# A change to a kernel

A Trainium2 kernel in raw Bass. Each change is traced through the code before it is run; then its result is given, and at the end why.

## The inputs

The reference program's inputs, by name, type and shape:

~~~text
x: float32 [8, 32, 512, 512]
L0_conv_finsler_params: float32 [32, 6]
L1_conv_w_ck: float32 [1, 32]
L1_conv_b_ck: float32 [1]
L1_conv_w_cq: float32 [32, 32]
L1_conv_b_cq: float32 [32]
L1_conv_w_sk: float32 [32, 32]
L1_conv_b_sk: float32 [32]
L1_conv_w_sq: float32 [32, 32]
L1_conv_b_sq: float32 [32]
L1_conv_w_f: float32 [32, 64]
L1_conv_b_f: float32 [32]
~~~

## The kernel

This version passes the check below. Parts that the changes do not touch are left out, as marked.

~~~python
from contextlib import ExitStack
import numpy as np
import concourse.bass as bass
from concourse import mybir
ALU = mybir.AluOpType
ACT = mybir.ActivationFunctionType
F32 = mybir.dt.float32
BF16 = mybir.dt.bfloat16
I32 = mybir.dt.int32
AX_X = mybir.AxisListType.X
RMAX = bass.bass_isa.ReduceOp.max
B, C, H, W = 8, 32, 512, 512
HW = H * W
P = 128
PAIRS = B // 2
R = 5
KS = 2 * R + 1
TAPS = KS * KS - 1
QUARTERS = 4
BANDS = P // (2 * QUARTERS)
TR, TC = H // BANDS, W // QUARTERS
HR, HC = TR + 2 * R, TC + 2 * R
BLK = TR * TC
XLEN = HR * HC + 12
CENTRE = R * HC + R
GC = 16
EPS = 1e-5
NEG = -1e30
ALPHA = 0.65
E_EXP = 2.0 * ALPHA / (2.0 * ALPHA - 1.0)
NU = (2.0 * ALPHA - 1.0) * (2.0 * ALPHA) ** (-E_EXP)
FIRST = 8
FIXED = 16
COUNT_AT = 9
GRP = 8
NEAR = 5
GROUPS = (TAPS - FIXED) // GRP
BETA = 8.0
OFFS = 24.0
KCAP = 16.5
AT = 4096
CH = 1024
NCH = AT // CH
LOADS = 16 * 4 * QUARTERS
STORES = 16 * 2 * QUARTERS
BW = 32
MT = AT // BW
QB = TAPS // QUARTERS
CONSTS = 2 + 5 * 4 + 2 * 4 + 3 * 4 + 2
_W = dict(ident=P, same=P, qfold=P, bd=P, img=2, fold=32, sel=8 * P, iota=TAPS, radial=TAPS, offq=QB)
# ... lines 51 to 54 left out
NCONST = _at
# ... lines 56 to 58 left out
    def put(name, a):
        c[:, CO[name][0]:CO[name][1]] = a
# ... lines 61 to 82 left out
def build(nc, x, fp, w_ck, b_ck, w_cq, b_cq, w_sk, b_sk, w_sq, b_sq, w_f, b_f, cst_d, basis_d, tie_d, out):
    x1_d = nc.dram_tensor("x1_scratch", [B, C, H, W], F32, kind="Internal").ap()
    ktab_d = nc.dram_tensor("ktab_scratch", [C, 2 * TAPS], F32, kind="Internal").ap()
    otab_d = nc.dram_tensor("otab_scratch", [C, TAPS], I32, kind="Internal").ap()
    with ExitStack() as ctx:
        def sb(name, shape, dt=F32):
            return ctx.enter_context(nc.sbuf_tensor(name, shape, dt))
        def sem(name):
            return ctx.enter_context(nc.semaphore(name))
# ... lines 92 to 96 left out
        at = [sb(f"att{s}", [P, AT]) for s in range(2)]
# ... lines 98 to 128 left out
        wv, wa, wb = (sb(n, [P, P]) for n in ("wv", "wa", "wb"))
# ... lines 130 to 132 left out
        def carve(rows, n):
            nonlocal carved
            carved += n
            return gxf[0:rows, carved - n:carved]
# ... lines 137 to 139 left out
        krow_o, orow_o = carve(32, 2 * TAPS), carve(32, TAPS).bitcast(I32)
        col = sb("col", [P, 24])
# ... lines 142 to 147 left out
        def cc(i):
            return col[:, i:i + 1]
        def const(name):
            return cst[:, CO[name][0]:CO[name][1]]
        ident = const("ident")
        sel = const("sel").rearrange("p (k m) -> p k m", k=8)
        ps_mix = ctx.enter_context(nc.psum_tensor("ps_mix", [P, CH], F32))
        ps_y = ctx.enter_context(nc.psum_tensor("ps_y", [P, CH], F32))
        ps_g = ctx.enter_context(nc.psum_tensor("ps_g", [P, CH], F32))
        ps_col = ctx.enter_context(nc.psum_tensor("ps_col", [P, 512], F32))
        ps_t = ctx.enter_context(nc.psum_tensor("ps_t", [P, 512], F32))
        small = ps_t[:, P:512]
        const_in = sem("const_in")
        tie_in = sem("tie_in")
        filled = sem("filled")
        tabs_out = sem("tabs_out")
        x_in = [sem(f"x_in{s}") for s in range(2)]
        row_in = [sem(f"row_in{s}") for s in range(2)]
# ... lines 166 to 188 left out
        ps_step = sem("ps_step")
# ... lines 190 to 194 left out
        y_out = sem("y_out")
# ... lines 196 to 202 left out
        to_act = sem("to_act")
        to_pool = sem("to_pool")
        pe_small = sem("pe_small")
        act_small = sem("act_small")
        dve_small = sem("dve_small")
        passed = sem("passed")
        tabs_small = sem("tabs_small")
        block = ctx.enter_context(nc.Block())
        def loop(eng, count, body, hook=None):
            if hook is not None:
                body(0, 0, hook)
                body(0, 1)
            with eng.Fori(0 if hook is None else 1, count // 2) as i:
                for u in range(2):
                    body(i, u)
        def own_wait(eng, semaphore, value):
            eng.wait_ge(semaphore, value)
            eng.sem_inc(passed, 1)
        def schedule():
            for g in range(PAIRS + 1):
                for blk in range(4):
                    yield g, blk
        def halo_loads(eng, g, c, s):
            X = xt[s][:, 0:HR * HC].rearrange("p (r c) -> p r c", c=HC)
            img = x.rearrange("b c h w -> c b h w")
            for q in range(QUARTERS):
# ... lines 229 to 236 left out
                for m in range(2):
                    base = src[0, m, TR - R:TR - R + HR, col0:col0 + n]
                    mid = bass.AP(base.tensor, base.offset, [[TR * W, BANDS - 2], [W, HR], [1, n]])
                    eng.dma_start(X[p0 + 2 + m:p0 + 30:2, :, lo:hi], mid).then_inc(x_in[s], 16)
                eng.dma_start(X[p0 + 30:p0 + 32, 0:TR + R, lo:hi],
                              src[0, :, H - TR - R:H, col0:col0 + n]).then_inc(x_in[s], 16)
        def stat_load(eng, g, c, dst, landed):
            base = x.rearrange("b c h w -> c b (h w)")[bass.ds(c, 1), 2 * g:2 * g + 2, 0:BLK]
            src = bass.AP(base.tensor, base.offset, [[BLK, HW // BLK], [C * HW, 2], [1, BLK]])
            eng.dma_start(dst[:, :], src).then_inc(landed, 16)
        from_one = (tap_done, sums_in, csum_out, csum_ready, xs_step, junk_w, mix_out, y_out, z_out, gx_ready, a_kept,
                    g_ready, x1_st[0], x1_st[1], out_st[0], out_st[1])
        def tile_of(a, b, t):
            base = a[b].rearrange("c h w -> c (h w)")[:, bass.ds(t * AT, AT)]
            return bass.AP(base.tensor, base.offset, [[HW // QUARTERS, QUARTERS], [HW, C], [1, AT]])
        @block.sync
        def _(sp):
            for s in from_one:
                sp.sem_inc(s, 1)
            sp.dma_start(cst[:, :], cst_d).then_inc(const_in, 16)
            sp.dma_start(basis[:, :], basis_d).then_inc(const_in, 16)
            for i, (w, lo) in enumerate(((w_sq, 0), (w_cq, 0), (w_f, 0), (w_f, 32), (w_sk, 0))):
                for q in range(QUARTERS):
                    sp.dma_start(wraw[:, i, 32 * q:32 * q + 32], w[:, lo:lo + 32]).then_inc(const_in, 16)
            with nc.allow_non_contiguous_dma("a few hundred elements, once"):
                for q in range(QUARTERS):
                    sp.dma_start(wckr[:, 32 * q:32 * q + 32], w_ck).then_inc(const_in, 16)
                    sp.dma_start(fpt[:, 32 * q:32 * q + 32], fp.rearrange("c k -> k c")).then_inc(const_in, 16)
                for i, b in enumerate((b_sq, b_cq, b_f)):
                    for q in range(4):
                        sp.dma_start(bcol[32 * q:32 * q + 32, i:i + 1],
                                     b.rearrange("(c a) -> c a", a=1)).then_inc(const_in, 16)
                sp.dma_start(bcol[:, 3:4], bass.AP(b_ck.tensor, b_ck.offset, [[0, P], [1, 1]])).then_inc(const_in, 16)
                sp.dma_start(bcol[0:32, 4:5], b_sk.rearrange("(c a) -> c a", a=1)).then_inc(const_in, 16)
            sp.dma_start(accf[:, 0:QB * TAPS], tie_d).then_inc(tie_in, 16)
            sp.wait_ge(tabs_small, 2)
            sp.dma_start(ktab_d, krow_o[:, :]).then_inc(tabs_out, 16)
            sp.dma_start(otab_d, orow_o[:, :]).then_inc(tabs_out, 16)
            def first_stat(i, u):
                sp.wait_ge(pre_free[u], i + 1)
                stat_load(sp, 0, 2 * i + u, pre[u], pre_in[u])
            loop(sp, C, first_stat)
            sp.wait_ge(tabs_out, 32)
            sp.wait_ge(filled, 4)
            for g, blk in schedule():
                img, phase = divmod(blk, 2)
                if g > 0 and blk == 0:
                    for s in range(2):
                        sp.wait_ge(x1_st[s], STORES * (C // 2) * g + 1)
                def attention_loads(i, u, g=g, blk=blk, img=img, phase=phase):
                    k = 2 * i + u
                    ls = ((g - 1) * 4 + blk) * 8 + k
                    stored = ((g - 1) * 2 + img) * 8 + (k if phase == 1 else 0)
                    for s in range(2):
                        sp.wait_ge(at_free[s], ls + 1)
                        sp.wait_ge(out_st[s], 16 * stored + 1)
                        sp.dma_start(at[s][:, :], tile_of(x1_d, 2 * (g - 1) + img, 2 * k + s)).then_inc(at_in[s], 16)
                def body(i, u, g=g, blk=blk):
                    if g == PAIRS:
                        attention_loads(i, u)
                        return
                    i2 = 4 * blk + i
                    c = 2 * i2 + u
                    sp.wait_ge(x_free[u], g * (C // 2) + i2 + 1)
                    krs = bass.AP(ktab_d.tensor, 0, [[2 * TAPS, C], [1, 2 * TAPS]])[bass.ds(c, 1), :]
                    sp.dma_start(krow[:, u, :], bass.AP(krs.tensor, krs.offset, [[0, P], [1, 2 * TAPS]])
                                 ).then_inc(row_in[u], 16)
                    sp.dma_start(orow[:, u, :], otab_d[bass.ds(c, 1), :]).then_inc(row_in[u], 16)
                    halo_loads(sp, g, c, u)
                    if g > 0:
                        attention_loads(i, u)
                    if g + 1 < PAIRS:
                        sp.wait_ge(pst_free, g * C + 2 * i2 + u + 1)
                        stat_load(sp, g + 1, 2 * i2 + u, pst, pst_in)
                loop(sp, 8, body)
        @block.gpsimd
        def _(pool):
            pool.memset(ones[:, :], 1.0).then_inc(filled, 1)
            pool.memset(xt[0][:, :], NEG).then_inc(filled, 1)
            pool.memset(xt[1][:, :], NEG).then_inc(filled, 1)
            pool.memset(cc(C_EK), -2.0 * OFFS).then_inc(filled, 1)
            to_pool_n = 0
            for g, blk in schedule():
                img, phase = divmod(blk, 2)
                if blk == 0 and g < PAIRS:
                    to_pool_n += 1
                    pool.wait_ge(to_pool, to_pool_n)
                def keys():
                    nonlocal to_pool_n
                    to_pool_n += 1
                    pool.wait_ge(to_pool, to_pool_n)
                    pool.tensor_tensor(wj[:, :, :], wsq.unsqueeze(1).to_broadcast([P, BW, P]),
                                       skr[:, :].unsqueeze(2).to_broadcast([P, BW, P]), ALU.mult).then_inc(wj_set, 1)
                def body(i, u, hook=None, g=g, blk=blk, img=img, phase=phase):
                    i2 = 4 * blk + i
                    n = g * C + 2 * i2 + u
                    c = 2 * i2 + u
                    if g < PAIRS:
                        own_wait(pool, cur_free[u], g * (C // 2) + i2 + 1)
                        pool.tensor_copy(cur[:, u, :], stat[:, bass.ds(c, 1), :].rearrange("p a k -> p (a k)")
                                         ).then_inc(cur_set, 1)
                        own_wait(pool, cur_set, n + 1)
                        pool.tensor_scalar(diag[:, u, :], ident, cur[:, u, 1:2], None, ALU.mult).then_inc(diag_set, 1)
                    if hook:
                        hook()
                    if g > 0:
                        k = 2 * i + u
                        ls = ((g - 1) * 4 + blk) * 8 + k
                        b = 2 * (g - 1) + img
                        if phase == 1:
                            kb = ((g - 1) * 2 + img) * 8 + k
                            own_wait(pool, g_ready, 8 * kb + 1)
                            pool.tensor_copy(selk[:, u, :], sel[:, bass.ds(k, 1), :].rearrange("p a m -> p (a m)")
                                             ).then_inc(selk_set, 1)
                    if g < PAIRS:
                        own_wait(pool, sums_in, n + 1 + 1)
                        pool.tensor_tensor(bnd[:, 0:2], ex[:, u, 0:4:2], ex[:, u, 1:4:2], ALU.add).then_inc(bnd_step, 1)
                        own_wait(pool, bnd_step, 4 * n + 1)
                        pool.tensor_scalar(bnd[:, 2:4], bnd[:, 0:2], 1e-37, 1.01, ALU.add, ALU.mult
                                           ).then_inc(bnd_step, 2)
                        own_wait(pool, bnd_step, 4 * n + 3)
                        pool.tensor_tensor(bnd[:, 0:1], bnd[:, 2:3], bnd[:, 3:4], ALU.mult).then_inc(bnd_step, 1)
                        own_wait(pool, counted, n + 1)
                        pool.partition_all_reduce(cntm[:, :], cntp[:, u:u + 1], P, RMAX).then_inc(cnt_step, 1)
                        own_wait(pool, cnt_step, 2 * n + 1)
                        pool.tensor_copy(cnt[:, u:u + 1], cntm[0:1, :]).then_inc(cnt_step, 1)
                    if g > 0 and phase == 0:
                        ka = ((g - 1) * 2 + img) * 8 + k
                        own_wait(pool, y_out, 8 * ls + 8 + 1)
                        pool.tensor_copy(atab[:, bass.ds(k, 1), :].rearrange("p a k -> p (a k)"), yacc[:, u, :]
                                         ).then_inc(a_kept, 1)
                loop(pool, 8, body, keys if g > 0 and phase == 0 else None)
        @block.scalar
        def _(act):
            A = nc.scalar.activation
# ... lines 372 to 376 left out
            act_in = 0
            def small_fn(out_, in_, fn, **kw):
                nonlocal act_in
                act_in += 1
                act.wait_ge(to_act, act_in)
                A(out_, in_, fn, **kw).then_inc(act_small, 1)
            act.wait_ge(pe_small, 1)
            A(kk[:, :], small[:, 0:TAPS], ACT.Exp, scale=-E_EXP).then_inc(act_small, 1)
            act.wait_ge(filled, 4)
            act_in += 1
            act.wait_ge(to_act, act_in)
            A(krow_o[:, TAPS:2 * TAPS], krow_o[:, TAPS:2 * TAPS], ACT.Exp, scale=BETA,
              bias=col[0:32, C_EK:C_EK + 1]).then_inc(tabs_small, 1)
            small_fn(cc(W_NORM), cc(W_NORM), ACT.Sqrt)
            def stat_tile(n, c, u, buf, landed, loads, freed):
                act.wait_ge(landed, 16 * loads)
                A(buf[:, :], buf[:, :], ACT.Identity, scale=-1.0 / BLK, accum_out=pacc[:, u, 1:2]
                  ).then_inc(ps_step, 1)
                act.wait_ge(ps_step, 3 * n + 1)
                A(buf[:, :], buf[:, :], ACT.Square, scale=-float(BLK), bias=pacc[:, u, 1:2],
                  accum_out=pacc[:, u, 2:3]).then_inc(ps_step, 1)
                own_wait(act, ps_step, 3 * n + 2)
                act.sem_inc(freed, 1)
                for f in range(2):
                    last = A(px[f][:, bass.ds(c, 1)], pacc[:, u, f + 1:f + 2], ACT.Identity)
                last.then_inc(ps_step, 1)
            loop(act, C, lambda i, u: stat_tile(2 * i + u, 2 * i + u, u, pre[u], pre_in[u], i + 1, pre_free[u]))
            act.wait_ge(ps_step, 3 * C)
            act.sem_inc(pst_free, 1)
            for g, blk in schedule():
                img, phase = divmod(blk, 2)
                if blk == 0 and g < PAIRS:
                    small_fn(st[:, 5, :], st[:, 4, :], ACT.Sqrt)
                    act_in += 1
                    act.wait_ge(to_act, act_in)
                def prepare(blk=blk, phase=phase):
                    nonlocal act_in
                    if blk == 0:
                        small_fn(st[:, 5, :], st[:, 4, :], ACT.Sqrt)
                    if phase == 1:
                        small_fn(cc(GATE), cc(REL), ACT.Tanh, scale=0.5)
                    act_in += 1
                    act.wait_ge(to_act, act_in)
                def body(i, u, hook=None, g=g, blk=blk, img=img, phase=phase):
                    i2 = 4 * blk + i
                    n = g * C + 2 * i2 + u
                    c = 2 * i2 + u
                    k = 2 * i + u
                    ls = ((g - 1) * 4 + blk) * 8 + k
                    def exp_sum(j, src, scale, bias, col_):
                        act.wait_ge(junk_w, 6 * n + j + 1)
                        ins = A(junk[:, 0:src.shape[1]], src, ACT.Exp, scale=cur[:, u, scale:scale + 1],
                                bias=cur[:, u, bias:bias + 1], accum_out=ex[:, u, col_:col_ + 1])
                        ins.then_inc(junk_w, 1)
                        return ins
                    def y_evac(e):
                        s = e // NCH
                        act.wait_ge(y_ready, 8 * ls + e + 1)
                        if phase == 0:
                            A(ps_y[:, :], ps_y[:, :], ACT.Square, bias=cc(BIASV),
                              accum_out=yacc[:, u, e:e + 1]).then_inc(y_out, 1)
                        else:
                            A(at[s][:, e % NCH * CH:(e % NCH + 1) * CH], ps_y[:, :], ACT.Identity,
                              bias=cc(BIASO)).then_inc(y_out, 1)
                    if g < PAIRS:
                        act.wait_ge(cur_set, n + 1)
                        act.wait_ge(x_in[u], LOADS * (g * (C // 2) + i2 + 1))
                        half = HR // 2 * HC
                        exp_sum(0, xt[u][:, 0:half], 3, 4, 0)
# ... lines 446 to 454 left out
                    if g > 0 and phase == 1:
                        for e in range(NCH):
                            y_evac(e)
                        act.wait_ge(y_out, 8 * ls + NCH + 1)
                        act.sem_inc(at_free[0], 1)
                        act.dma_start(tile_of(out, 2 * (g - 1) + img, 2 * k + 0), at[0][:, :]
                                      ).then_inc(out_st[0], 16)
                    if g > 0 and phase == 1:
                        for e in range(NCH, 2 * NCH):
                            y_evac(e)
                        act.wait_ge(y_out, 8 * ls + 2 * NCH + 1)
                        act.sem_inc(at_free[1], 1)
                        act.dma_start(tile_of(out, 2 * (g - 1) + img, 2 * k + 1), at[1][:, :]
                                      ).then_inc(out_st[1], 16)
                    if g > 0 and phase == 0:
                        ka = ((g - 1) * 2 + img) * 8 + k
                        act.wait_ge(a_kept, ka + 1)
                        for s in range(2):
                            act.wait_ge(z_ready, 2 * ka + s + 1)
                            A(gates[:, bass.ds((2 * k + s) * MT, MT)], ps_t[:, 0:MT], ACT.Tanh, scale=0.5,
                              bias=cc(BIASZ)).then_inc(z_out, 1)
                            for e in range(NCH * s, NCH * s + NCH):
                                y_evac(e)
                            act.wait_ge(y_out, 8 * ls + 4 * s + 4 + 1)
                            act.sem_inc(at_free[s], 1)
                    if g < PAIRS - 1:
                        stat_tile(n + C, c, u, pst, pst_in, n + 1, pst_free)
                    if g < PAIRS:
                        for e in range(NCH):
                            act.wait_ge(mix_ready, 4 * n + e + 1)
                            A(acc[u][:, e * CH:(e + 1) * CH], ps_mix[:, :], ACT.Identity, bias=cur[:, u, 2:3],
                              accum_out=xacc[:, u, e:e + 1]).then_inc(mix_out, 1)
                        act.wait_ge(mix_out, 4 * n + 4 + 1)
                        act.sem_inc(cur_free[u], 1)
# ... lines 489 to 494 left out
                        A(xacc[:, u, 0:4], xacc[:, u, 0:4],
                          ACT.Identity, scale=-1.0 / BLK, accum_out=xacc[:, u, 5:6]).then_inc(xs_step, 1)
                        act.wait_ge(xs_step, 4 * n + 1 + 1)
                        for j in range(2):
                            act.wait_ge(junk_w, 6 * n + 4 + j + 1)
                            A(junk[:, 0:BLK // 2], acc[u][:, j * BLK // 2:(j + 1) * BLK // 2], ACT.Square,
                              bias=xacc[:, u, 5:6], accum_out=xacc[:, u, j:j + 1]).then_inc(junk_w, 1)
                        act.wait_ge(junk_w, 6 * n + 6 + 1)
                        A(xacc[:, u, 0:2], xacc[:, u, 0:2], ACT.Identity, accum_out=xacc[:, u, 7:8]
                          ).then_inc(xs_step, 1)
                        own_wait(act, xs_step, 4 * n + 2 + 1)
                        for f in range(2):
                            A(p1[f][:, bass.ds(c, 1)], xacc[:, u, 5 + 2 * f:6 + 2 * f], ACT.Identity
                              ).then_inc(xs_step, 1)
                        own_wait(act, csum_ready, n + 1 + 1)
                        A(csum[:, bass.ds(c, 1), :].rearrange("p a k -> p (a k)"), ps_col[:, 0:2], ACT.Identity
                          ).then_inc(csum_out, 1)
                        act.sem_inc(acc_free[u], 1)
                loop(act, 8, body, prepare if g > 0 else None)
            for s in range(2):
                act.wait_ge(out_st[s], 16 * 8 * B + 1)
        @block.tensor
        def _(pe):
            M = nc.tensor.matmul
            for s in range(2):
                pe.sem_inc(x_free[s], 1)
            ins = 0
            def wait_operands():
                nonlocal ins
                ins += 1
                pe.wait_ge(to_pe, ins)
            def rep(a):
                return a.unsqueeze(1).to_broadcast([a.shape[0], QUARTERS, 32])
            pe.wait_ge(const_in, 16 * CONSTS)
            pe.wait_ge(filled, 1)
            M(small[:, 0:TAPS], fpt[:, :], basis[:, :], start=True, stop=True).then_inc(pe_small, 1)
            wait_operands()
# ... lines 532 to 541 left out
            M(small[0:32, 2:3], wraw[:, 4, 0:32], ones[0:32, 0:1], start=True, stop=True).then_inc(pe_small, 1)
            def stats():
                for _ in range(2):
                    wait_operands()
                    M(small[:, 0:C], const("same"), st[:, 0, :], start=True, stop=True).then_inc(pe_small, 1)
            for g, blk in schedule():
                img, phase = divmod(blk, 2)
                if blk == 0 and g < PAIRS:
                    stats()
                def prepare(blk=blk, img=img, phase=phase):
                    if blk == 0:
                        stats()
                        wait_operands()
                        for f in range(4):
                            last = M(small[:, 2 * f:2 * f + 2], tb4[:, f, :, :].rearrange("p q c -> p (q c)"), ident[:, 0:2], start=True, stop=True)
                        for m in range(2):
                            last = M(small[0:32, 32 * m + 32:32 * m + 64], csum[:, :, m], const("fold"), start=True, stop=True)
                        last.then_inc(pe_small, 1)
                    if phase == 0:
                        wait_operands()
                        M(small[:, 0:1], wv[:, :], cols[:, 0, img:img + 1], start=True, stop=True)
                        M(small[:, 1:2], wsq, cc(RM), start=True, stop=True).then_inc(pe_small, 1)
                        wait_operands()
                        M(small[:, 0:BW], ones[0:32, :], pp[:, :], start=True, stop=True).then_inc(pe_small, 1)
                        pe.wait_ge(wj_set, 2 * (g - 1) + img + 1)
                    if phase == 1:
                        wait_operands()
                        M(small[:, 0:1], const("qfold"), cc(ASUM), start=True, stop=True).then_inc(pe_small, 1)
                        wait_operands()
                        M(small[:, 0:1], wckp, cc(ZC), start=True, stop=True).then_inc(pe_small, 1)
                        wait_operands()
                        M(small[:, 0:1], wcq, cc(UC), start=True, stop=True)
                        M(small[:, 1:2], wck, cols[:, 3, img:img + 1], start=True, stop=True).then_inc(pe_small, 1)
                        wait_operands()
                        M(small[:, 0:1], wa[:, :], cols[:, 0, img:img + 1], start=True, stop=True
                          ).then_inc(pe_small, 1)
                def body(i, u, hook=None, g=g, blk=blk, img=img, phase=phase):
                    i2 = 4 * blk + i
                    n = g * C + 2 * i2 + u
                    k = 2 * i + u
                    ls = ((g - 1) * 4 + blk) * 8 + k
                    if hook:
                        hook()
                    if g > 0 and phase == 0:
                        ka = ((g - 1) * 2 + img) * 8 + k
                        for s in range(2):
                            pe.wait_ge(z_out, 2 * ka + s + 1)
                            pe.wait_ge(at_in[s], 16 * (ls + 1))
                            runs = at[s][:, :].rearrange("p (m j) -> p j m", j=BW)
                            for j in range(BW):
                                last = M(ps_t[:, 0:MT], wj[:, j, :], runs[:, j, :], start=(j == 0), stop=(j == BW - 1))
                            last.then_inc(z_ready, 1)
                            for e in range(NCH * s, NCH * s + NCH):
                                pe.wait_ge(y_out, 8 * ls + e + 1)
                                for h in range(2):
                                    lo = e % NCH * CH + 512 * h
                                    last = M(ps_y[:, 512 * h:512 * h + 512], wv[:, :], at[s][:, lo:lo + 512],
                                             start=True, stop=True)
                                last.then_inc(y_ready, 1)
                    if g > 0 and phase == 1:
                        kb = ((g - 1) * 2 + img) * 8 + k
                        def spread(e):
                            q = e // 2
                            pe.wait_ge(gx_ready, 8 * kb + e + 1)
                            for h in range(2):
                                lo = e % 2 * CH + 512 * h
                                last = M(ps_g[:, 512 * h:512 * h + 512], selk[32 * q:32 * q + 32, u, :],
                                         gates[32 * q:32 * q + 32, lo:lo + 512], start=True, stop=True)
                            last.then_inc(g_ready, 1)
                        pe.wait_ge(selk_set, kb + 1)
                        spread(0)
                        for e in range(2 * NCH):
                            if e % NCH == 0:
                                pe.wait_ge(at_in[e // NCH], 16 * (ls + 1))
                            if e + 1 < 2 * NCH:
                                spread(e + 1)
                            pe.wait_ge(y_out, 8 * ls + e + 1)
                            pe.wait_ge(gx_ready, 8 * kb + e + 1 + 1)
                            for h in range(2):
                                lo = e % NCH * CH + 512 * h
                                yh = ps_y[:, 512 * h:512 * h + 512]
                                M(yh, wa[:, :], at[e // NCH][:, lo:lo + 512], start=True, stop=False)
                                last = M(yh, wb[:, :], gx[:, e % 2, 512 * h:512 * h + 512], start=False, stop=True)
                            last.then_inc(y_ready, 1)
                    if g < PAIRS:
                        pe.wait_ge(diag_set, n + 1)
                        pe.wait_ge(tap_done, TAPS * (n + 1) + 1)
                        X = xt[u][:, 0:HR * HC].rearrange("p (r c) -> p r c", c=HC)
                        for e in range(NCH):
                            pe.wait_ge(mix_out, 4 * n + e + 1)
                            for h in range(2):
                                r0 = (e * CH + 512 * h) // TC
                                mh = ps_mix[:, 512 * h:512 * h + 512]
                                M(mh, ident, X[:, R + r0:R + r0 + 512 // TC, R:R + TC], start=True, stop=False)
                                last = M(mh, diag[:, u, :], acc[u][:, r0 * TC:r0 * TC + 512], start=False, stop=True)
                            last.then_inc(mix_ready, 1)
                        pe.wait_ge(mix_ready, 4 * n + 4)
                        pe.sem_inc(x_free[u], 1)
                        pe.wait_ge(csum_out, n + 1)
                        pe.wait_ge(mix_out, 4 * n + 4 + 1)
                        for r in range(TR):
                            last = M(ps_col[:, 0:2], acc[u][:, r * TC:(r + 1) * TC], const("img"),
                                     start=(r == 0), stop=(r == TR - 1))
                        last.then_inc(csum_ready, 1)
                loop(pe, 8, body, prepare if g > 0 else None)
        @block.vector
        def _(dve):
            V = nc.vector
            links = 0
            pe_n = 0
            act_n = 0
# ... lines 653 to 670 left out
            def tt(out_, a, b, op):
                link(V.tensor_tensor(out_, a, b, op))
            def stt(out_, a, s, b, o0, o1):
                link(V.scalar_tensor_tensor(out_, a, s, b, o0, o1))
# ... lines 675 to 733 left out
            link(V.reciprocal(cc(W_IDEN), cc(TMP)))
            def stats(nmean, sq):
                ts(st[:, 0, :], nmean[:, :], -float(BLK), None, ALU.mult)
                dve.sem_inc(to_pe, 1)
                from_pe()
                link(V.tensor_copy(st[:, 2, :], small[:, 0:C]))
                def grouped(out_, in_, scale, bias):
                    pair = in_.rearrange("p (g a) -> p g a", a=2)
                    tt(st[:, 5, 0:GC], pair[:, :, 0], pair[:, :, 1], ALU.add)
                    ts(out_.rearrange("p (g a) -> p g a", a=2), st[:, 5, 0:GC].unsqueeze(2).to_broadcast([P, GC, 2]),
                       scale, bias, ALU.mult, ALU.add)
                grouped(st[:, 1, :], st[:, 2, :], 0.5 / HW, 0.0)
                stt(st[:, 3, :], nmean[:, :], 1.0, st[:, 1, :], ALU.mult, ALU.add)
                stt(st[:, 4, :], st[:, 3, :], float(BLK), st[:, 3, :], ALU.mult, ALU.mult)
                tt(st[:, 0, :], st[:, 4, :], sq[:, :], ALU.add)
                dve.sem_inc(to_pe, 1)
                from_pe()
                link(V.tensor_copy(st[:, 7, :], small[:, 0:C]))
                grouped(st[:, 4, :], st[:, 7, :], 0.5 / HW, EPS)
                dve.sem_inc(to_act, 1)
                from_act()
                link(V.reciprocal(st[:, 6, :], st[:, 5, :]))
                tt(st[:, 6, :], st[:, 6, :], st[:, 4, :], ALU.mult)
                tt(st[:, 3, :], st[:, 6, :], st[:, 5, :], ALU.add)
                ts(st[:, 3, :], st[:, 3, :], 0.5, None, ALU.mult)
                link(V.reciprocal(st[:, 6, :], st[:, 3, :]))
            def prepare_pair():
                stats(px[0], px[1])
                link(V.tensor_copy(stat[:, :, 0], st[:, 3, :]))
                link(V.tensor_copy(stat[:, :, 1], st[:, 6, :]))
                stt(stat[:, :, 2], st[:, 1, :], -1.0, st[:, 6, :], ALU.mult, ALU.mult)
                ts(stat[:, :, 3], st[:, 6, :], BETA, None, ALU.mult)
                ts(stat[:, :, 4], stat[:, :, 2], BETA, -OFFS, ALU.mult, ALU.add)
                ts(stat[:, :, 5], st[:, 6, :], -BETA, None, ALU.mult)
                ts(stat[:, :, 6], stat[:, :, 2], -BETA, -OFFS, ALU.mult, ALU.add)
                ts(stat[:, :, 7], st[:, 6, :], 0.0, None, ALU.mult)
                dve.sem_inc(to_pool, 1)
                dve.sem_inc(to_act, 1)
# ... lines 772 to 785 left out
            def prepare_gates(img):
                m, r = cols[:, 0, img:img + 1], cols[:, 1, img:img + 1]
                ts(wv[:, :], ipw, r, None, ALU.mult)
                tt(cc(RM), r, m, ALU.mult)
                dve.sem_inc(to_pe, 1)
                from_pe()
                ts(cc(BIASV), small[:, 0:1], -1.0, None, ALU.mult)
                tt(cc(BIASZ), bcol[:, 0:1], small[:, 1:2], ALU.subtract)
                ts(cc(TMP), m, float(HW // BW), None, ALU.mult)
                tt(cc(WRC)[0:32], cc(WS_SUM)[0:32], r[0:32], ALU.mult)
                ts(pp[:, :], classes[:, img, :], cc(TMP)[0:32], cc(WRC)[0:32], ALU.subtract, ALU.mult)
                ts(cc(TMP)[0:32], bcol[0:32, 4:5], float(HW // BW), None, ALU.mult)
                ts(pp[:, :], pp[:, :], cc(TMP)[0:32], None, ALU.add)
                dve.sem_inc(to_pe, 1)
                from_pe()
                ts(skb[:, :], small[:, 0:BW], 1.0 / HW, None, ALU.mult)
                link(V.tensor_reduce(cc(SKSUM), skb[:, :], AX_X, ALU.add))
                ts(skr[:, :], skb[:, :], r, None, ALU.mult)
                dve.sem_inc(to_pool, 1)
                ts(cc(BIASZ), cc(BIASZ), cc(SKSUM), 0.5, ALU.mult, ALU.mult)
                dve.sem_inc(to_act, 1)
            def prepare_output(g, img):
                m, r = cols[:, 0, img:img + 1], cols[:, 1, img:img + 1]
                b2, sh = cols[:, 2, img:img + 1], cols[:, 3, img:img + 1]
                dve.wait_ge(a_kept, 8 * (2 * (g - 1) + img + 1) + 1)
                dve.wait_ge(y_out, 8 * (8 * (4 * (g - 1) + 2 * img + 1)) + 1)
                link(V.tensor_reduce(cc(ASUM), atab[:, :, :].rearrange("p a b -> p (a b)"), AX_X, ALU.add))
                dve.sem_inc(to_pe, 1)
                from_pe()
                tt(cc(ZC), small[:, 0:1], b2, ALU.subtract)
                ts(cc(ZC), cc(ZC), 0.5, None, ALU.mult)
                dve.sem_inc(to_pe, 1)
                from_pe()
                tt(cc(KP), small[:, 0:1], cc(W_IDEN), ALU.mult)
                stt(cc(UC), cc(KP), -0.5, cc(ZC), ALU.mult, ALU.add)
                tt(cc(UC), cc(UC), cc(W_IALPHA), ALU.mult)
                stt(cc(UC), sh, bcol[:, 3:4], cc(UC), ALU.mult, ALU.add)
                dve.sem_inc(to_pe, 1)
                from_pe()
                stt(cc(TMP), bcol[:, 3:4], float(HW), small[:, 1:2], ALU.mult, ALU.add)
                tt(cc(TMP), cc(TMP), bcol[:, 1:2], ALU.mult)
                tt(cc(REL), small[:, 0:1], cc(TMP), ALU.add)
                dve.sem_inc(to_act, 1)
                from_act()
                ts(cc(GATE), cc(GATE), -0.5, 0.5, ALU.mult, ALU.add)
                tt(cc(RG), cc(GATE), r, ALU.mult)
                ts(cc(R5), r, 0.5, None, ALU.mult)
                ts(wtmp, wf2, cc(R5), None, ALU.mult)
                stt(wa[:, :], wf1, cc(RG), wtmp, ALU.mult, ALU.add)
                tt(wa[:, :], wa[:, :], ident, ALU.add)
                ts(wb[:, :], wtmp, -1.0, None, ALU.mult)
                dve.sem_inc(to_pe, 1)
                from_pe()
                tt(cc(TMP), bcol[:, 2:3], m, ALU.add)
                tt(cc(BIASO), cc(TMP), small[:, 0:1], ALU.subtract)
                dve.sem_inc(to_act, 1)
            for g, blk in schedule():
                img, phase = divmod(blk, 2)
                if blk == 0 and g < PAIRS:
                    dve.wait_ge(ps_step, 3 * (g + 1) * C)
                    prepare_pair()
                def prepare(g=g, blk=blk, img=img, phase=phase):
                    if blk == 0:
                        dve.wait_ge(xs_step, 4 * g * C + 1)
                        dve.wait_ge(csum_out, g * C + 1)
                        prepare_attention()
                    if phase == 0:
                        prepare_gates(img)
                    else:
                        prepare_output(g, img)
                def body(i, u, hook=None, g=g, blk=blk, img=img, phase=phase):
                    i2 = 4 * blk + i
                    n = g * C + 2 * i2 + u
                    k = 2 * i + u
                    ls = ((g - 1) * 4 + blk) * 8 + k
                    kb = ((g - 1) * 2 + img) * 8 + k
                    def gate_chunk(e):
                        if e % NCH == 0:
                            dve.wait_ge(at_in[e // NCH], 16 * (ls + 1))
                        if e >= 2:
                            dve.wait_ge(y_ready, 8 * ls + e - 1)
                        dve.wait_ge(g_ready, 8 * kb + e + 1 + 1)
                        V.scalar_tensor_tensor(gx[:, e % 2, :], at[e // NCH][:, e % NCH * CH:(e % NCH + 1) * CH],
                                               cols[:, 0, img:img + 1], ps_g[:, :], ALU.subtract, ALU.mult
                                               ).then_inc(gx_ready, 1)
# ... lines 871 to 877 left out
                    def shifted(off):
                        return xt[u][:, bass.ds(off, TR * HC)].rearrange("p (r c) -> p r c", c=HC)[:, :, 0:TC]
                    def block_of(a):
                        return a[:, :].rearrange("p (r c) -> p r c", c=TC)
                    def offsets(t0, count):
                        return nc.values_load_multi_w_load_instructions(
                            orow[0:1, u, bass.ds(t0, count)], engines=[mybir.EngineType.DVE], min_val=0,
# ... lines 885 to 893 left out
                    for t in range(FIXED):
# ... lines 895 to 901 left out
                            dve.wait_ge(pen_set, n + 1)
                        dve.wait_ge(tap_done, TAPS * n + t + 1)
                        V.scalar_tensor_tensor(block_of(accf if t < FIRST else acc[u]), shifted(off[t]),
                                               pen[:, u, t:t + 1], in1, ALU.subtract, ALU.max).then_inc(tap_done, 1)
                        if hook and t == FIRST - 1:
                            hook()
                        if g > 0 and phase == 1 and t >= FIXED - 2 * NCH:
                            gate_chunk(t - (FIXED - 2 * NCH))
                        if t == COUNT_AT:
                            dve.wait_ge(bnd_step, 4 * n + 4)
                            V.tensor_scalar(flag[:, :], krow[:, u, TAPS:2 * TAPS], bnd[:, 0:1], 0.0, ALU.is_lt, ALU.add,
                                            accum_out=cntp[:, u:u + 1]).then_inc(counted, 1)
                    own_wait(dve, cnt_step, 2 * n + 2)
                    need = dve.value_load(cnt[0:1, u:u + 1], min_val=0, max_val=TAPS)
                    def tap_groups(lo, hi):
                        with dve.Fori(lo, hi) as grp:
                            t0 = FIXED + grp * GRP
                            with dve.If(t0 < need):
                                off = offsets(t0, GRP)
                                for j in range(GRP):
                                    def tap(j=j):
                                        dve.wait_ge(tap_done, TAPS * n + t0 + j + 1)
                                        V.scalar_tensor_tensor(
                                            block_of(acc[u]), shifted(off[j]), pen[:, u, bass.ds(t0 + j, 1)],
                                            block_of(acc[u]), ALU.subtract, ALU.max).then_inc(tap_done, 1)
                                    if j == 0:
                                        tap()
                                        continue
                                    with dve.If(t0 + j < need):
                                        tap()
                                    with dve.Else():
                                        dve.sem_inc(tap_done, 1)
                            with dve.Else():
                                dve.sem_inc(tap_done, GRP)
                    tap_groups(0, NEAR)
                    with dve.If(FIXED + NEAR * GRP < need):
                        tap_groups(NEAR, GROUPS)
                    with dve.Else():
                        dve.sem_inc(tap_done, (GROUPS - NEAR) * GRP)
                loop(dve, 8, body, prepare if g > 0 else None)
_INS = ["x", "L0_conv_finsler_params", "L1_conv_w_ck", "L1_conv_b_ck", "L1_conv_w_cq", "L1_conv_b_cq", "L1_conv_w_sk",
        "L1_conv_b_sk", "L1_conv_w_sq", "L1_conv_b_sq", "L1_conv_w_f", "L1_conv_b_f"]
def kernel(**inputs):
    import concourse.bacc as _bacc
    from concourse.bass_utils import run_bass_kernel_spmd as _run
    nc = _bacc.Bacc("TRN2", target_bir_lowering=False, num_devices=1)
    arrays, args = {}, []
    named = [(n, np.ascontiguousarray(inputs[n])) for n in _INS] + list(shape_constants().items())
    for name, a in named:
        arrays[f"in_{name}"] = a
        args.append(nc.dram_tensor(f"in_{name}", a.shape, mybir.dt.from_np(a.dtype), kind="ExternalInput").ap())
    args.append(nc.dram_tensor("out_0", (B, C, H, W), F32, kind="ExternalOutput").ap())
    build(nc, *args)
    r = _run(nc, [arrays], core_ids=[0])
    return r.results[0]["out_0"]
~~~

## The check

Each version is built for the chip and then run in the instruction-level simulator with its race detector on. The run must end, and the outputs must be finite and agree with the reference within bounds. A version can fail by a data race, a semaphore race, a deadlock, NaN or inf, wrong values, a read of memory that it has not written, or a refusal by the build. The simulator fills memory that was never written with NaN and refuses most reads of bytes that still belong to an earlier tile.

## Change 1, to the kernel above

~~~diff
--- before.py
+++ after.py
@@ -156,6 +156,8 @@
         ps_g = ctx.enter_context(nc.psum_tensor("ps_g", [P, CH], F32))
         ps_col = ctx.enter_context(nc.psum_tensor("ps_col", [P, 512], F32))
         ps_t = ctx.enter_context(nc.psum_tensor("ps_t", [P, 512], F32))
+        def y_bank(g, e):
+            return (ps_mix if g == PAIRS and e % 2 else ps_y), (2 if g == PAIRS else 1)
         small = ps_t[:, P:512]
         const_in = sem("const_in")
         tie_in = sem("tie_in")
@@ -208,13 +210,16 @@
         passed = sem("passed")
         tabs_small = sem("tabs_small")
         block = ctx.enter_context(nc.Block())
-        def loop(eng, count, body, hook=None):
+        def loop(eng, count, body, hook=None, late=None):
             if hook is not None:
                 body(0, 0, hook)
                 body(0, 1)
-            with eng.Fori(0 if hook is None else 1, count // 2) as i:
+            with eng.Fori(0 if hook is None else 1, count // 2 - (late is not None)) as i:
                 for u in range(2):
                     body(i, u)
+            if late is not None:
+                body(count // 2 - 1, 0)
+                body(count // 2 - 1, 1, late=late)
         def own_wait(eng, semaphore, value):
             eng.wait_ge(semaphore, value)
             eng.sem_inc(passed, 1)
@@ -269,13 +274,13 @@
                 sp.dma_start(bcol[:, 3:4], bass.AP(b_ck.tensor, b_ck.offset, [[0, P], [1, 1]])).then_inc(const_in, 16)
                 sp.dma_start(bcol[0:32, 4:5], b_sk.rearrange("(c a) -> c a", a=1)).then_inc(const_in, 16)
             sp.dma_start(accf[:, 0:QB * TAPS], tie_d).then_inc(tie_in, 16)
-            sp.wait_ge(tabs_small, 2)
-            sp.dma_start(ktab_d, krow_o[:, :]).then_inc(tabs_out, 16)
-            sp.dma_start(otab_d, orow_o[:, :]).then_inc(tabs_out, 16)
             def first_stat(i, u):
                 sp.wait_ge(pre_free[u], i + 1)
                 stat_load(sp, 0, 2 * i + u, pre[u], pre_in[u])
             loop(sp, C, first_stat)
+            sp.wait_ge(tabs_small, 2)
+            sp.dma_start(ktab_d, krow_o[:, :]).then_inc(tabs_out, 16)
+            sp.dma_start(otab_d, orow_o[:, :]).then_inc(tabs_out, 16)
             sp.wait_ge(tabs_out, 32)
             sp.wait_ge(filled, 4)
             for g, blk in schedule():
@@ -327,7 +332,7 @@
                     pool.wait_ge(to_pool, to_pool_n)
                     pool.tensor_tensor(wj[:, :, :], wsq.unsqueeze(1).to_broadcast([P, BW, P]),
                                        skr[:, :].unsqueeze(2).to_broadcast([P, BW, P]), ALU.mult).then_inc(wj_set, 1)
-                def body(i, u, hook=None, g=g, blk=blk, img=img, phase=phase):
+                def body(i, u, hook=None, late=None, g=g, blk=blk, img=img, phase=phase):
                     i2 = 4 * blk + i
                     n = g * C + 2 * i2 + u
                     c = 2 * i2 + u
@@ -382,12 +387,6 @@
                 A(out_, in_, fn, **kw).then_inc(act_small, 1)
             act.wait_ge(pe_small, 1)
             A(kk[:, :], small[:, 0:TAPS], ACT.Exp, scale=-E_EXP).then_inc(act_small, 1)
-            act.wait_ge(filled, 4)
-            act_in += 1
-            act.wait_ge(to_act, act_in)
-            A(krow_o[:, TAPS:2 * TAPS], krow_o[:, TAPS:2 * TAPS], ACT.Exp, scale=BETA,
-              bias=col[0:32, C_EK:C_EK + 1]).then_inc(tabs_small, 1)
-            small_fn(cc(W_NORM), cc(W_NORM), ACT.Sqrt)
             def stat_tile(n, c, u, buf, landed, loads, freed):
                 act.wait_ge(landed, 16 * loads)
                 A(buf[:, :], buf[:, :], ACT.Identity, scale=-1.0 / BLK, accum_out=pacc[:, u, 1:2]
@@ -403,12 +402,21 @@
             loop(act, C, lambda i, u: stat_tile(2 * i + u, 2 * i + u, u, pre[u], pre_in[u], i + 1, pre_free[u]))
             act.wait_ge(ps_step, 3 * C)
             act.sem_inc(pst_free, 1)
+            act.wait_ge(filled, 4)
+            act_in += 1
+            act.wait_ge(to_act, act_in)
+            A(krow_o[:, TAPS:2 * TAPS], krow_o[:, TAPS:2 * TAPS], ACT.Exp, scale=BETA,
+              bias=col[0:32, C_EK:C_EK + 1]).then_inc(tabs_small, 1)
+            small_fn(cc(W_NORM), cc(W_NORM), ACT.Sqrt)
             for g, blk in schedule():
                 img, phase = divmod(blk, 2)
-                if blk == 0 and g < PAIRS:
+                def pair_std():
+                    nonlocal act_in
                     small_fn(st[:, 5, :], st[:, 4, :], ACT.Sqrt)
                     act_in += 1
                     act.wait_ge(to_act, act_in)
+                if g == 0 and blk == 0:
+                    pair_std()
                 def prepare(blk=blk, phase=phase):
                     nonlocal act_in
                     if blk == 0:
@@ -417,7 +425,7 @@
                         small_fn(cc(GATE), cc(REL), ACT.Tanh, scale=0.5)
                     act_in += 1
                     act.wait_ge(to_act, act_in)
-                def body(i, u, hook=None, g=g, blk=blk, img=img, phase=phase):
+                def body(i, u, hook=None, late=None, g=g, blk=blk, img=img, phase=phase):
                     i2 = 4 * blk + i
                     n = g * C + 2 * i2 + u
                     c = 2 * i2 + u
@@ -431,12 +439,13 @@
                         return ins
                     def y_evac(e):
                         s = e // NCH
+                        yb = y_bank(g, e)[0]
                         act.wait_ge(y_ready, 8 * ls + e + 1)
                         if phase == 0:
-                            A(ps_y[:, :], ps_y[:, :], ACT.Square, bias=cc(BIASV),
+                            A(yb[:, :], yb[:, :], ACT.Square, bias=cc(BIASV),
                               accum_out=yacc[:, u, e:e + 1]).then_inc(y_out, 1)
                         else:
-                            A(at[s][:, e % NCH * CH:(e % NCH + 1) * CH], ps_y[:, :], ACT.Identity,
+                            A(at[s][:, e % NCH * CH:(e % NCH + 1) * CH], yb[:, :], ACT.Identity,
                               bias=cc(BIASO)).then_inc(y_out, 1)
                     if g < PAIRS:
                         act.wait_ge(cur_set, n + 1)
@@ -479,6 +488,8 @@
                             act.sem_inc(at_free[s], 1)
                     if g < PAIRS - 1:
                         stat_tile(n + C, c, u, pst, pst_in, n + 1, pst_free)
+                    if late:
+                        late()
                     if g < PAIRS:
                         for e in range(NCH):
                             act.wait_ge(mix_ready, 4 * n + e + 1)
@@ -510,7 +521,7 @@
                         A(csum[:, bass.ds(c, 1), :].rearrange("p a k -> p (a k)"), ps_col[:, 0:2], ACT.Identity
                           ).then_inc(csum_out, 1)
                         act.sem_inc(acc_free[u], 1)
-                loop(act, 8, body, prepare if g > 0 else None)
+                loop(act, 8, body, prepare if g > 0 else None, pair_std if g < PAIRS - 1 and blk == 3 else None)
             for s in range(2):
                 act.wait_ge(out_st[s], 16 * 8 * B + 1)
         @block.tensor
@@ -546,7 +557,7 @@
                     M(small[:, 0:C], const("same"), st[:, 0, :], start=True, stop=True).then_inc(pe_small, 1)
             for g, blk in schedule():
                 img, phase = divmod(blk, 2)
-                if blk == 0 and g < PAIRS:
+                if g == 0 and blk == 0:
                     stats()
                 def prepare(blk=blk, img=img, phase=phase):
                     if blk == 0:
@@ -575,7 +586,7 @@
                         wait_operands()
                         M(small[:, 0:1], wa[:, :], cols[:, 0, img:img + 1], start=True, stop=True
                           ).then_inc(pe_small, 1)
-                def body(i, u, hook=None, g=g, blk=blk, img=img, phase=phase):
+                def body(i, u, hook=None, late=None, g=g, blk=blk, img=img, phase=phase):
                     i2 = 4 * blk + i
                     n = g * C + 2 * i2 + u
                     k = 2 * i + u
@@ -592,10 +603,11 @@
                                 last = M(ps_t[:, 0:MT], wj[:, j, :], runs[:, j, :], start=(j == 0), stop=(j == BW - 1))
                             last.then_inc(z_ready, 1)
                             for e in range(NCH * s, NCH * s + NCH):
-                                pe.wait_ge(y_out, 8 * ls + e + 1)
+                                yb, deep = y_bank(g, e)
+                                pe.wait_ge(y_out, 8 * ls + e + 2 - deep)
                                 for h in range(2):
                                     lo = e % NCH * CH + 512 * h
-                                    last = M(ps_y[:, 512 * h:512 * h + 512], wv[:, :], at[s][:, lo:lo + 512],
+                                    last = M(yb[:, 512 * h:512 * h + 512], wv[:, :], at[s][:, lo:lo + 512],
                                              start=True, stop=True)
                                 last.then_inc(y_ready, 1)
                     if g > 0 and phase == 1:
@@ -615,14 +627,17 @@
                                 pe.wait_ge(at_in[e // NCH], 16 * (ls + 1))
                             if e + 1 < 2 * NCH:
                                 spread(e + 1)
-                            pe.wait_ge(y_out, 8 * ls + e + 1)
+                            yb, deep = y_bank(g, e)
+                            pe.wait_ge(y_out, 8 * ls + e + 2 - deep)
                             pe.wait_ge(gx_ready, 8 * kb + e + 1 + 1)
                             for h in range(2):
                                 lo = e % NCH * CH + 512 * h
-                                yh = ps_y[:, 512 * h:512 * h + 512]
+                                yh = yb[:, 512 * h:512 * h + 512]
                                 M(yh, wa[:, :], at[e // NCH][:, lo:lo + 512], start=True, stop=False)
                                 last = M(yh, wb[:, :], gx[:, e % 2, 512 * h:512 * h + 512], start=False, stop=True)
                             last.then_inc(y_ready, 1)
+                    if late:
+                        late()
                     if g < PAIRS:
                         pe.wait_ge(diag_set, n + 1)
                         pe.wait_ge(tap_done, TAPS * (n + 1) + 1)
@@ -643,7 +658,7 @@
                             last = M(ps_col[:, 0:2], acc[u][:, r * TC:(r + 1) * TC], const("img"),
                                      start=(r == 0), stop=(r == TR - 1))
                         last.then_inc(csum_ready, 1)
-                loop(pe, 8, body, prepare if g > 0 else None)
+                loop(pe, 8, body, prepare if g > 0 else None, stats if g < PAIRS - 1 and blk == 3 else None)
         @block.vector
         def _(dve):
             V = nc.vector
@@ -841,8 +856,11 @@
                 dve.sem_inc(to_act, 1)
             for g, blk in schedule():
                 img, phase = divmod(blk, 2)
-                if blk == 0 and g < PAIRS:
-                    dve.wait_ge(ps_step, 3 * (g + 1) * C)
+                if g == 0 and blk == 0:
+                    dve.wait_ge(ps_step, 3 * C)
+                    prepare_pair()
+                def next_pair(g=g):
+                    dve.wait_ge(ps_step, 3 * (g + 2) * C)
                     prepare_pair()
                 def prepare(g=g, blk=blk, img=img, phase=phase):
                     if blk == 0:
@@ -853,7 +871,7 @@
                         prepare_gates(img)
                     else:
                         prepare_output(g, img)
-                def body(i, u, hook=None, g=g, blk=blk, img=img, phase=phase):
+                def body(i, u, hook=None, late=None, g=g, blk=blk, img=img, phase=phase):
                     i2 = 4 * blk + i
                     n = g * C + 2 * i2 + u
                     k = 2 * i + u
@@ -905,6 +923,8 @@
                                                pen[:, u, t:t + 1], in1, ALU.subtract, ALU.max).then_inc(tap_done, 1)
                         if hook and t == FIRST - 1:
                             hook()
+                        if late and t == FIXED - 1:
+                            late()
                         if g > 0 and phase == 1 and t >= FIXED - 2 * NCH:
                             gate_chunk(t - (FIXED - 2 * NCH))
                         if t == COUNT_AT:
@@ -938,7 +958,7 @@
                         tap_groups(NEAR, GROUPS)
                     with dve.Else():
                         dve.sem_inc(tap_done, (GROUPS - NEAR) * GRP)
-                loop(dve, 8, body, prepare if g > 0 else None)
+                loop(dve, 8, body, prepare if g > 0 else None, next_pair if g < PAIRS - 1 and blk == 3 else None)
 _INS = ["x", "L0_conv_finsler_params", "L1_conv_w_ck", "L1_conv_b_ck", "L1_conv_w_cq", "L1_conv_b_cq", "L1_conv_w_sk",
         "L1_conv_b_sk", "L1_conv_w_sq", "L1_conv_b_sq", "L1_conv_w_f", "L1_conv_b_f"]
 def kernel(**inputs):
~~~

### Trace

1. The hunks in order.
- `y_bank(g, e)`: picks `ps_mix` for odd e when g == PAIRS, otherwise `ps_y`; the depth is 2 when g == PAIRS, otherwise 1.
- `loop`: new `late`; the last pair of trips leaves the Fori and is written out, the final one with `late`.
- SP: the table stores (`ktab_d`, `otab_d`, `tabs_out`) move behind the `first_stat` loop.
- Pool, ACT, PE and DVE bodies: new `late` parameter. Pool keeps the plain loop.
- ACT: the `krow_o` Exp and the `W_NORM` Sqrt move behind the first statistics loop; `pair_std` runs at g=0 and then as `late`; `y_evac` uses `y_bank`.
- PE: `stats` at g=0 and then as `late`; both y loops use `y_bank` and wait `8 * ls + e + 2 - deep`.
- DVE: `next_pair` waits `ps_step` and calls `prepare_pair` as `late` at `t == FIXED - 1`.

2. `y_bank`, g=4. For e, PE waits `y_out >= 8*ls + e`. SP seeds `y_out` with 1, so this value means chunk e-2 has been evacuated. For e=0 it means chunk 6 of the previous trip. The bank of e was last used by e-2, so reuse is ordered. The first ps_mix use is e=1 of ls=96: the mix for n=127 was read before PE passed `mix_out >= 4*n + 5`. ACT reads the same bank that PE wrote, after `y_ready >= 8*ls + e + 1`. This closes. For g<4, depth 1 gives the old wait `8*ls + e + 1`.

3. gx reuse at depth 2. `gate_chunk(e)` for e>=2 waits `y_ready >= 8*ls + e - 1`, which is the completion of chunk e-2, the last reader of gx slot e%2. It does not depend on the y bank. This closes.

4. Loop bounds. Count is 8: with a hook, trips k=0,1 are written out, the Fori covers i=1,2, and `body(3, 0)` and `body(3, 1, late=late)` end it. Without a hook the Fori covers i=0..2. k=0..7 are each run once. SP and Pool keep i up to 3 in the Fori, with the same trips. This closes.

5. Start-up order. ACT now runs 32 `stat_tile` calls before the `krow_o` Exp. SP runs `first_stat` first, waiting only `pre_free`, and only then `tabs_small >= 2`. Those loads need nothing from the tables, and ACT's `stat_tile` needs only `pre_in`, so no cycle is visible. DVE waits in `from_act` for the Sqrt, which ACT reaches after its loop. ACT's order of `to_act` counts is Exp, Sqrt, then `pair_std`, the same as before. Where `pre` lies in SBUF is left out, as are the DVE start-up lines; whether it overlaps something used meanwhile cannot be decided here.

6. Does the moved `prepare_pair` overwrite `stat` too early? It runs at c=31. Pool copies `stat[:, c, :]` to `cur`, and later issues the `bnd_step` operations after own waits that include `cur_set`. DVE passes `bnd_step >= 4*n + 4` at t=9, so the last copy is complete by t=15. `prepare_attention` at the next g still follows `prepare_pair`, as before. This closes as far as printed.

7. First `late`: g=0, blk=3, i=3, u=1, so n=31. DVE waits `ps_step >= 3*2*32 = 192`. ACT's `stat_tile(63, ...)` raises the count to 3*64 = 192 before ACT's own `late`. Phase is 1 but g=0, so there are no y chunks ahead of it. ACT needs `junk_w`, `cur_set`, `x_in` and `pst_in`; SP's load for it needs `pst_free`, which the previous tile gives. PE at this point stands in `stats()`, before the mix. DVE then raises `to_pe` twice and `to_act`; PE answers both `wait_operands`, ACT answers the Sqrt. ACT does its extra `to_act` wait, met by the final increment in `prepare_pair`. No cycle shows in the printed lines (some ACT and DVE lines of `body` are left out).

8. Second `late`: g=1, blk=3, k=7. Here n=63, ls=31, kb=(0*2+1)*8+7=15. Now phase==1 and g>0, so DVE interleaves gates: `if g > 0 and phase == 1 and t >= FIXED - 2 * NCH: gate_chunk(t - (FIXED - 2 * NCH))`. With FIXED=16 and NCH=4, `gate_chunk(0)` comes at t=8 and `gate_chunk(7)` at t=15. The new lines `if late and t == FIXED - 1: late()` stand above it, so at t=15 DVE calls `next_pair` before `gate_chunk(7)`. Can its wait be met without chunk 7?

9. The wait is `ps_step >= 3*(1+2)*32 = 288`. Only `stat_tile` increments `ps_step` in the printed code, three times per tile. After the tile for n+C=94 the value is 285. The last three come from `stat_tile(95, ...)` in ACT's body for n=63.

10. ACT's order in that body is `exp_sum`, then `y_evac(0..3)`, the store, `y_evac(4..7)`, the second store, and only after that `stat_tile`. `y_evac(7)` waits `y_ready >= 8*31 + 8 = 256`. Its comparison on the engine queue precedes the tile, so ACT cannot reach the tile first.

11. PE for e=7 waits `gx_ready >= 8*kb + e + 2 = 129`. The seed is 1, and 15 earlier tiles gave 120, so chunks 0..6 bring it to 128. The only printed increment left is `gate_chunk(7)`. PE does not issue the matmuls of e=7, and `y_ready` stays at 255.

12. The ring: DVE holds at ps_step 285 of 288 before `gate_chunk(7)`; PE holds at gx_ready 128 of 129; ACT holds at y_ready 255 of 256 before `stat_tile(95)`. Could the omitted lines break it? Lines 871 to 877 lie just after `gate_chunk`, and a chunk 7 issued there as well would duplicate the call at t=15 and upset the counts; the printed call site is explicit. Lines 446 to 454 sit before the y evacuations and the tile call is printed after them. DVE executes in order; the Trainium skill describes its queue as strict FIFO, so nothing passes the blocked wait.

13. Weighing. Bank alternation, loop trips and the g=0 handoff close. The ring of step 12 depends on no timing: it is met on every schedule at g=1, blk=3, last trip, well before any output of that tile. The possible overlap of `pre` with table data is unseen and not shown. The forecast is a deadlock among DVE, ACT and PE.

Verdict before the run: it deadlocks (chance of passing: 3 in 100).

### Result

The version deadlocked.

~~~text
DeadlockException: Deadlock detected!
simulate(): machine quiescent with 31 timeline(s) still parked — deadlock:
  Core 0: ACT waits for PE, PE waits for DVE, DVE waits for ACT.
  The program has branches, so an instruction said to be still to come may never run.
  Core 0: ACT is stuck at I-10834 (Activation, kernel.py:448): y_ready (Sem143) is 255 and must be >= 256. PE I-20296 (Matmult, kernel.py:637) would add 1, but comes 3 instructions after I-20293, where PE is stuck; 400 more instructions would add to it.
  Core 0: PE is stuck at I-20293 (Matmult, kernel.py
~~~

## Trying a fix

Step 12 found this ring. The message confirms ACT at `y_ready` 255 of 256 and PE three instructions before its increment; it is cut at PE's line, so DVE's counts are unseen. The repair must issue `gate_chunk(7)` before `late()`, as ACT and PE already place `late` after their y chunks.

~~~diff
--- before.py
+++ after.py
@@ -924,8 +924,8 @@
                         if hook and t == FIRST - 1:
                             hook()
+                        if g > 0 and phase == 1 and t >= FIXED - 2 * NCH:
+                            gate_chunk(t - (FIXED - 2 * NCH))
                         if late and t == FIXED - 1:
                             late()
-                        if g > 0 and phase == 1 and t >= FIXED - 2 * NCH:
-                            gate_chunk(t - (FIXED - 2 * NCH))
                         if t == COUNT_AT:
                             dve.wait_ge(bnd_step, 4 * n + 4)
~~~

With `gate_chunk(7)` first, `gx_ready` reaches 129, PE finishes chunk 7, ACT passes 256 and runs `stat_tile(95)`, which brings `ps_step` to 288; the handoff at g=2 closes alike. No count changes. The g=4 bank switch is reached for the first time: its e=0 wait admits chunk 7 of ls=95 pending in `ps_y`, but PE's earlier `mix_out` wait already follows that evacuation. Races in left-out lines remain the main risk. Chance of passing: 87 in 100.

The patched version passed the check.

The pass shows that no wait in the ring stays blocked, the handoff at g=2 included, and that the g=4 bank switch runs under the race detector; the patched version was not run on a chip. The swap cures the fault and adds no wait. It gives up nothing of the change: `late()` still runs at t=15, before the tap groups. No other printed place needs mending.

## Why change 1 failed

The deciding rule comes from the code: an increment must not stand behind a wait that needs it, directly or through other engines. Before the change, `prepare_pair` ran ahead of the next pair's blk=0 loop, when DVE had already issued every `gate_chunk` of the trip before, so ACT could always reach its last tile. The waits depend on no timing, so a chip would hang too; not run.

The trace in hindsight. The forecast was right, and steps 8 to 12 decided it.

Step 2 is false in "The bank of e was last used by e-2": at ls=96, e=0, `ps_y` was last used by chunk 7 of ls=95, since g=3 uses only `ps_y` for y, and `y_out >= 768` covers only chunk 6. What orders it is the earlier `mix_out >= 4*127 + 5`, which ACT satisfies after that evacuation.

Step 13 is false in "well before any output of that tile": ACT passes `y_out >= 253` and issues the store from `at[0]` before it blocks at chunk 7.

Step 5 left the place of `pre` open; the patched version keeps that order and passes.

To carry over. When a block that waits for another engine is moved into an interleaved loop body, list the increments that this engine still issues after it, and check that the awaited engine needs none of them, directly or through other engines, before it makes the awaited increment. Try the first trip in which the moved block and the interleaved work both run (here the last trip of g=1, blk=3, not that of g=0).
